# A change to a kernel

A Trainium2 kernel in raw Bass. Each change is traced through the code before it is run; then its result is given, and at the end why.

## The inputs

The reference program's inputs, by name, type and shape:

~~~text
x: float32 [4, 2048, 512]
ctx_1024: float32 [4, 77, 512]
mask_BxS2_bf0: bool [4, 77]
mask_BxS2_bk1: bool [4, 77]
g_xattn: float32 [2]
g_ffn: float32 [2]
L0_xattn_conv_w: float32 [4, 512, 512]
L0_xattn_conv_b: float32 [512]
L0_ffn_weight: float32 [512, 512]
L0_ffn_bias: float32 [512]
L1_xattn_U_w: float32 [512, 512]
L1_xattn_D_param: float32 [1, 512]
L1_ffn_Wr: float32 [512, 8]
L1_ffn_W1: float32 [8, 512, 2048]
L1_ffn_W2: float32 [8, 2048, 512]
~~~

## The kernel

This version passes the check below. Parts that the changes do not touch are left out, as marked.

~~~python
import math
from contextlib import ExitStack
import concourse.bass as bass
from concourse import mybir
F32 = mybir.dt.float32
F32R = mybir.dt.float32r
BF16 = mybir.dt.bfloat16
FP8 = mybir.dt.float8e4
I32 = mybir.dt.int32
U8 = mybir.dt.uint8
ALU = mybir.AluOpType
ACT = mybir.ActivationFunctionType
AX = mybir.AxisListType
P = 128
EPS = 1e-5
def ds(start, size):
    return bass.ds(start, size)
def flamingo_two_layers(nc, x, ctx, kmask, g_xattn, g_ffn, conv_w, conv_b, ffn_w, ffn_b, u_w, d_param,
                        wr, w1, w2, out):
    B, S, D = x.shape
    L = ctx.shape[1]
    E, _, F = w1.shape
    RATE = conv_w.shape[0]
    KB = D // P
    T = 4
    G = T * P
# ... lines 27 to 30 left out
    TC = (L - RATE) // RATE + 1
    CW = TC * RATE
    KEEP_A = HALF - TC
    BLK = 32
    NB = D // BLK
    CAP = int(1.25 * N / E)
    CT = CAP // P
    NC = E * CT
    CH = 2
# ... lines 40 to 42 left out
    MAXU = 2 * E
# ... lines 44 to 50 left out
    comp_d = nc.dram_tensor("comp_d", [B * TC, D], F32, kind="Internal").ap()
# ... lines 52 to 59 left out
    with top:
        def mem(stack):
            return lambda name, shape, dt: stack.enter_context(nc.sbuf_tensor(name, shape, dt))
        def sem(name):
            return top.enter_context(nc.semaphore(name))
# ... lines 65 to 70 left out
        bank = [top.enter_context(nc.psum_tensor(f"bank{i}", [P, 512], F32)) for i in range(8)]
# ... lines 72 to 80 left out
        def tb(name, shape, dt):
            size = math.prod(shape[1:]) * {F32: 4, F32R: 4, I32: 4, BF16: 2, FP8: 1}[dt]
            smalls_size[0] += -(-size // 32) * 32
            return tok.enter_context(nc.sbuf_tensor(name, shape, dt))
# ... lines 85 to 92 left out
        gbias = tb("gbias", [P, D], F32)
# ... lines 94 to 122 left out
        xs = tb("xs", [P, T, D], F32)
# ... lines 124 to 130 left out
        uw_hi = tb("uw_hi", [P, KB, D], F32R)
        uw_lo = tb("uw_lo", [P, KB, D], F32R)
        X = tb("X", [P, T * T, D], F32)
        LATE = NG - 2
        v_sd = sem("v_sd")
        s_xs, s_x, s_uq, s_cx, s_t, s_x3, s_y, s_slot = (sem("s_" + n) for n in ("xs", "x", "uq", "cx", "t", "x3", "y", "slot"))
        g_u, g_x1, g_xb, g_xd, g_y = (sem("g_" + n) for n in ("u", "x1", "xb", "xd", "y"))
        a_n1, a_bh, a_sq, a_ch, a_uh, a_st, a_al, a_th, a_tt, a_sd, a_re, a_mc, a_md, a_lt = (
            sem("a_" + n) for n in ("n1", "bh", "sq", "ch", "uh", "st", "al", "th", "tt", "sd", "re", "mc", "md", "lt"))
        p_bt, p_bm, p_ct, p_cu, p_cs, p_cr, p_ca, p_co, p_la, p_lb, p_dp, p_lt = (
            sem("p_" + n) for n in ("bt", "bm", "ct", "cu", "cs", "cr", "ca", "co", "la", "lb", "dp", "lt"))
# ... lines 142 to 146 left out
        LN = 2 * T + 1
# ... lines 148 to 159 left out
        def wait(eng, s, value):
            if isinstance(value, int) and value <= 0:
                assert value == 0
                return
            eng.wait_ge(s, value)
# ... lines 165 to 168 left out
        def groups(t):
            if not isinstance(t, int):
                return tuple(t - n if n else t for n in range(STAGES))
            return tuple(t - n if 0 <= t - n < NG else None for n in range(STAGES))
        def pipeline(eng, body, first, end=STEPS):
# ... lines 174 to 180 left out
        with setup:
            st = mem(setup)
            cw_b = st("cw_b", [P, RATE // 2, KB, D], F32)
            wf = st("wf", [P, KB, D], F32)
            uf = st("uf", [P, KB, D], F32)
            xc = st("xc", [CW, B, D], F32)
            us, umean, unm = st("us", [P, KB], F32), st("umean", [P, KB], F32), st("unm", [P, KB], F32)
            onesr = st("onesr", [P, P], F32R)
            wr_c = st("wr_c", [P, KB, E], F32)
            cwf = st("cwf", [L, B, E], F32)
            g_raw = st("g_raw", [P, 4], F32)
            fb_raw = st("fb_raw", [P, D], F32)
            cb_raw = st("cb_raw", [P, D], F32)
            dp = st("dp", [P, KB], F32)
            km = st("km", [L, B], U8)
# ... lines 196 to 201 stand in the diff
            comp = X[0:B * TC, 3 * T, :]
            xcT = X[:, 2 * T:3 * T - 1, :].rearrange("p t d -> p (t d)")[:, 0:KB * B * CW].rearrange("p (k c) -> p k c", k=KB)
            wq8 = X[:, 3 * T - 1, :].bitcast(FP8).rearrange("p (k d) -> p k d", k=KB)
            slot0 = st("slot0", [P, NC, 2], F32)
            wab = st("wab", [P, KB * NB], F32)
            wsc = st("wsc", [P, KB * NB], F32)
            win = st("win", [P, KB * NB], F32)
            xst = st("xst", [CW, B, 6], F32)
            xmv = st("xmv", [CW, B, 2], F32)
            xln = st("xln", [CW, B], F32)
            xrs = st("xrs", [CW, B], F32)
            cx = st("cx", [L, B, D], F32)
            cxT_hi = st("cxT_hi", [P, KB, B * L], F32R)
            cxT_lo = st("cxT_lo", [P, KB, B * L], F32R)
            uqf = X[:, 3 * T + 1:4 * T, :].rearrange("p t d -> p (t d)")[:, 0:KB * B * L].rearrange("p (k l) -> p k l", k=KB)
            cx_hl = st("cx_hl", [L, B, 2, D], F32R)
            uq_hl = st("uq_hl", [P, B, 2, KB, L], F32R)
            l_gate, l_bias, l_small, l_wf, l_uf, l_cx, l_xc, l_wr = (
                sem("l_" + n) for n in ("gate", "bias", "small", "wf", "uf", "cx", "xc", "wr"))
            l_cw = [sem(f"l_cw{r}") for r in range(RATE)]
            k_pool, k_gates, k_dve = sem("k_pool"), sem("k_gates"), sem("k_dve")
            k_wdq, k_cxlo = sem("k_wdq"), sem("k_cxlo")
            k_pe, k_act = sem("k_pe"), sem("k_act")
            w_init, w_comp, w_uq, w_cx = sem("w_init"), sem("w_comp"), sem("w_uq"), sem("w_cx")
            CXP = 6
# ... lines 227 to 244 stand in the diff
                       for n, at in enumerate(banks)}
            bank_of.update({"comp": 7, "keysum": 7, "wrsum": 7, "anyk": 7, "cwr": 5})
            POOL_STEPS = 14
            def cx_width(n):
                return (min(CXP * n + CXP, KB * B) - CXP * n) * L
            def cx_turned(t, n):
                return t[:, :, :].rearrange("p k c -> p (k c)")[:, CXP * n * L:CXP * n * L + cx_width(n)]
            wr_total = bank[bank_of["wrsum"]][:, 320:320 + E]
            any_total = bank[bank_of["anyk"]][:, 352:352 + B]
            cwr_bank = bank[bank_of["cwr"]][0:L, 384:384 + B * 2 * E].rearrange("l (b w) -> l b w", b=B)
        x2T_hi = tb("x2T_hi", [P, KB, G], F32R)
        x2T_lo = tb("x2T_lo", [P, KB, G], F32R)
        up_hi = tb("up_hi", [P, KB, G], F32R)
        up_lo = tb("up_lo", [P, KB, G], F32R)
# ... lines 259 to 265 left out
        uq = tb("uq", [P, 2, KB, L], F32R)
# ... lines 267 to 286 left out
        def scratch(n):
            at = taken[0]
# ... lines 289 to 296 left out
        before = scratch((E + 1) * E)
# ... lines 298 to 308 left out
        with exp:
# ... lines 310 to 345 left out
            u_T, u_ih, u_il, u_m1, u_h = (sem("u_" + n) for n in ("T", "ih", "il", "m1", "h"))
# ... lines 347 to 360 left out
            def expert_units(eng, e):
                begin = load(eng, unit_first[:, ds(e, 1)], MAXU)
                end = load(eng, unit_first[:, ds(e + 1, 1)], MAXU, 1)
# ... lines 364 to 381 left out
            def experts_on_gpsimd(pool, last_y):
# ... lines 383 to 397 left out
                def chunk_inputs(c):
                    at = load(pool, chunk_col[:, ds(c, 1)], NC - CH)
# ... lines 400 to 404 left out
                def unit_inputs(u):
                    at = load(pool, unit_col[:, ds(u, 1)], NC - 1)
# ... lines 407 to 410 left out
                def unit(u):
# ... lines 412 to 419 left out
                    at = load(pool, unit_col[:, ds(u, 1)], NC - 1)
# ... lines 421 to 425 left out
                def chunk(c):
# ... lines 427 to 435 left out
                    at = load(pool, chunk_col[:, ds(c, 1)], NC - CH)
# ... lines 437 to 456 left out
                with pool.Fori(0, E - 1) as e:
                    begin, end = expert_units(pool, e)
# ... lines 459 to 465 left out
                begin, end = expert_units(pool, E - 1)
# ... lines 467 to 484 left out
            def experts_on_scalar(act):
# ... lines 486 to 549 left out
                def experts():
# ... lines 551 to 561 left out
                    begin, end = expert_units(act, 0)
# ... lines 563 to 569 left out
                    with act.Fori(1, E - 1) as e:
                        begin, end = expert_units(act, e)
# ... lines 572 to 577 left out
                    begin, end = expert_units(act, E - 1)
# ... lines 579 to 584 left out
            def experts_on_tensor(pe):
# ... lines 586 to 598 left out
                def unit(e, u, c):
# ... lines 600 to 629 left out
                    opening = c is None
# ... lines 631 to 685 left out
                begin, end = expert_units(pe, 0)
# ... lines 687 to 695 left out
                with pe.Fori(1, E - 1) as e:
                    begin, end = expert_units(pe, e)
# ... lines 698 to 703 left out
                begin, end = expert_units(pe, E - 1)
# ... lines 705 to 709 left out
            def experts_on_vector(dve):
                def chunk_inputs(c):
                    for i in range(CH):
                        dve.wait_ge(e_ih, c * CH + i + 1)
                        dve.tensor_tensor(inT_lo[:, :, i * P:i * P + P], tbk[i][:, :].rearrange("p (k c) -> p k c", k=KB),
                                          inT_hi[:, :, i * P:i * P + P].bitcast(F32), ALU.subtract).then_inc(e_il, 1)
                def unit_inputs(u):
                    dve.wait_ge(u_ih, u + 1)
                    dve.tensor_tensor(uT_lo[:, :, :], unit_tb[:, :].rearrange("p (k c) -> p k c", k=KB),
                                      uT_hi[:, :, :].bitcast(F32), ALU.subtract).then_inc(u_il, 1)
                def split_w2(e, f):
                    dve.wait_ge(e_h2, e * FB + f + 1)
                    dve.tensor_tensor(w2_lo[:, f, :], w2_block(f), w2_hi[:, f, :].bitcast(F32),
                                      ALU.subtract).then_inc(e_split[f % RING], 1)
                LAG = BEHIND + 2
                def opening_chunk(u):
                    for i in range(CH):
                        dve.wait_ge(o_ih, u * CH + i + 1)
                        dve.tensor_tensor(inT_lo[:, :, i * P:i * P + P], acc[i][:, :].rearrange("p (k c) -> p k c", k=KB),
                                          inT_hi[:, :, i * P:i * P + P].bitcast(F32), ALU.subtract).then_inc(o_il, 1)
                def unit(u, opening=False):
                    def turned(q):
                        dve.wait_ge(u_hh, u * NF + q + 1)
                        dve.tensor_tensor(huT_lo[:, q % 2, :, :],
                                          turned_bank[q % 2][:, :].rearrange("p (f c) -> p f c", f=FQ),
                                          huT_hi[:, q % 2, :, :].bitcast(F32), ALU.subtract).then_inc(u_hl, 1)
# ... lines 736 to 745 left out
                    dve.scalar_tensor_tensor(out=obu[:, :], in0=unit_acc[:, :], scalar=gpu[:, 0:1], in1=xgu[:, :],
                                             op0=ALU.mult, op1=ALU.add).then_inc(u_out, 1)
# ... lines 748 to 766 left out
                def first_low(which, f):
                    fs = slice(f * P, f * P + P)
                    if which == 1:
                        dve.wait_ge(e_h1, f + 1)
                        dve.wait_ge(p_cs, NG)
                        dve.tensor_tensor(w1_lo[:, :, fs], w1_block(f), w1_hi[:, :, fs].bitcast(F32),
                                          ALU.subtract).then_inc(e_split[f % RING], 1)
# ... lines 774 to 780 left out
                def experts():
# ... lines 782 to 791 left out
                    begin, end = expert_units(dve, 0)
# ... lines 793 to 800 left out
                    with dve.Fori(1, E - 1) as e:
                        begin, end = expert_units(dve, e)
# ... lines 803 to 808 left out
                    begin, end = expert_units(dve, E - 1)
                    with dve.Fori(begin, end) as u:
# ... lines 811 to 817 left out
        @block.sync
        def _(sp):
            def rows(r0, n):
                return xf[ds(r0, n), :]
            def load_group(b, q):
# ... lines 823 to 839 stand in the diff
                    wait(sp, v_x3, T * (g - 3))
                    settled(sp)
                sp.dma_start(X[:, q * T:q * T + T, :], rows(r, G).rearrange("(j p) d -> p j d", p=P)).then_inc(s_x, 16)
            def load_keys(b):
                wait(sp, p_cs, NQ * b)
                settled(sp)
                sp.dma_start(uq[:, :, :, :].bitcast(F32).rearrange("p w k l -> p (w k l)"),
# ... lines 847 to 863 left out
            def load_taps(r):
                half_r = (cw_a, cw_b)[r // (RATE // 2)]
                sp.dma_start(half_r[:, r % (RATE // 2), :, :], cwv[r, :, :, :]).then_inc(l_cw[r], 16)
# ... lines 867 to 871 left out
            sp.dma_start(wf[:, :, :], ffn_w.rearrange("(k p) i -> p k i", p=P)).then_inc(l_wf, 16)
# ... lines 873 to 877 left out
            for l0, l1 in ((0, P // 2), (P // 2, L)):
                sp.dma_start(cx[l0:l1, :, :], ctx[:, l0:l1, :].rearrange("b l d -> l b d")).then_inc(l_cx, 16)
            with nc.allow_non_contiguous_dma(reason="small transposed loads"):
                sp.dma_start(dp[:, :], d_param.rearrange("o (k p) -> p (o k)", p=P)).then_inc(l_small, 16)
                sp.dma_start(km[:, :], kmask.rearrange("b l -> l b")).then_inc(l_small, 16)
            sp.dma_start(wr_sb[:, :, :], wr.rearrange("(k p) e -> p k e", p=P)).then_inc(l_wr, 16)
            sp.wait_ge(k_dve, dve_at["zero"])
# ... lines 885 to 889 left out
            sp.wait_ge(k_dve, dve_at["comp"])
            for r0, r1 in ((0, P // 2), (P // 2, B * TC)):
                sp.dma_start(comp_d[r0:r1, :], X[r0:r1, 3 * T, :]).then_inc(w_comp, 16)
# ... lines 893 to 896 left out
            sp.wait_ge(k_act, act_at[f"cxhi{B - 1}"])
            sp.dma_start(cx_d.rearrange("b l c -> l b c"),
                         cx_hl[:, :, :, :].bitcast(F32).rearrange("l b w d -> l b (w d)")).then_inc(w_cx, 16)
            sp.wait_ge(k_act, act_at[f"uqhi{KB - 1}"])
            sp.wait_ge(k_dve, dve_at[f"uqlo{KB - 1}"])
            sp.dma_start(uq_d.rearrange("b p c -> p b c"),
                         uq_hl[:, :, :, :, :].bitcast(F32).rearrange("p b w k l -> p b (w k l)")).then_inc(w_uq, 16)
# ... lines 904 to 921 left out
        def _(pool):
# ... lines 923 to 929 left out
            def y_of(g):
# ... lines 931 to 933 left out
                for j in range(T):
                    pool.tensor_scalar(y[:, j:j + 1, :], x3[:, ds((g % 2) * T + j, 1), :], y_sc[:, j:j + 1], y_nb[:, j:j + 1],
                                       ALU.mult, ALU.add).then_inc(g_y, 1)
            def body(z, a, b, c, d, e, beside=None):
                if a is not None:
                    r = (a % T) * T
                    wait(pool, s_x, 16 * (a + 1))
                    wait(pool, g_u, T * (a + 1))
                    settled(pool)
                    for j in range(T):
                        pool.tensor_tensor(X[:, ds(r + j, 1), :], X[:, ds(r + j, 1), :], xs[:, j:j + 1, :],
                                           ALU.add).then_inc(g_x1, 1)
                if beside is not None:
                    beside()
                if e is not None:
                    if e < NG - 1:
                        y_of(e)
                    scatter_slots(e)
                if a is not None:
                    wait(pool, v_q, T * (a + 1))
                    settled(pool)
                    for j in range(T):
                        pool.tensor_tensor(n1[:, j, :].rearrange("p (n c) -> p n c", c=BLK),
                                           q8[:, j, :].rearrange("p (n c) -> p n c", c=BLK),
                                           s64[:, j, :].unsqueeze(2).to_broadcast([P, NB, BLK]),
                                           ALU.mult).then_inc(g_xd, 1)
                    wait(pool, a_n1, T * (a + 1))
                    wait(pool, g_x1, T * (a + 1))
                    settled(pool)
                    for j in range(T):
                        pool.tensor_tensor(X[:, ds(r + j, 1), :], X[:, ds(r + j, 1), :],
                                           gbias[:, :].unsqueeze(1), ALU.add).then_inc(g_xb, 1)
                if z is not None:
                    wait(pool, v_ln["a"], (LN + 2) * (z + 1))
                    settled(pool)
                    for j in range(T):
                        pool.tensor_scalar(xs[:, j, :], xs[:, j, :], a_sc[:, j:j + 1], ln["a"][3][:, j:j + 1],
                                           ALU.mult, ALU.add).then_inc(g_u, 1)
# ... lines 972 to 1024 left out
        def _(act):
# ... lines 1026 to 1032 left out
            def normed(kind, dst, src, s):
                for j in range(T):
                    act.activation(dst[:, j, :], src(j), ACT.Identity, bias=ln[kind][3][:, j:j + 1],
                                   scale=ln[kind][2][:, j:j + 1]).then_inc(s, 1)
            def squares(x, g, total, nm, sq, s, added, told, spare):
                wait(act, added, T * (g + 1))
                act.activation(nm[:, :], total[:, :], ACT.Copy, scale=-1.0 / D).then_inc(told, 1)
# ... lines 1040 to 1045 left out
            def rstd_of_squares(kind, g, sq, s, rs):
                wait(act, s, T * (g + 1))
                act.activation(lv[kind][:, :], sq[:, :], ACT.Ln, bias=eps[:, :], scale=1.0 / D).then_inc(a_rs[kind], 1)
                wait(act, a_rs[kind], 2 * g + 1)
                settled(act)
                act.activation(rs, lv[kind][:, :], ACT.Exp, scale=-0.5).then_inc(a_rs[kind], 1)
            def rstd_late(g):
# ... lines 1053 to 1055 left out
                act.activation(rs_d[:, :], lv["d"][:, :], ACT.Exp, scale=-0.5).then_inc(a_rs["d"], 1)
            def late(g):
                return isinstance(g, int) and g >= LATE
            def body(z, a, b, c, d, e, beside=(None, None)):
# ... lines 1060 to 1064 left out
                def up(h):
# ... lines 1066 to 1070 left out
                    act.activation(up_hi[:, h, :], u_banks[h % 2][:, :], ACT.Relu).then_inc(a_uh, 1)
                def quantised_hi(j):
# ... lines 1073 to 1077 left out
                    act.activation(xdT_hi[:, :, j * P:j * P + P],
                                   q_banks[j % 2][:, :].rearrange("p (k i) -> p k i", k=KB), ACT.Copy).then_inc(a_bh, 1)
                def second_hi(j):
# ... lines 1081 to 1086 left out
                    act.activation(x2T_hi[:, :, j * P:j * P + P],
                                   x_banks[j][:, :].rearrange("p (k i) -> p k i", k=KB), ACT.Copy).then_inc(a_ch, 1)
# ... lines 1089 to 1091 left out
                if d is not None:
                    wait(act, v_sm, 3 * d + 2)
                    settled(act)
                    for j in range(T):
                        act.activation(al[:, j, :], p_sc[:, j, :], ACT.Exp, bias=nbx[:, j:j + 1],
                                       scale=rs_c[:, ds((d % T) * T + j, 1)], accum_out=ssm[:, j:j + 1]).then_inc(a_al, 1)
                if final(d):
                    chances()
                if d is not None:
# ... lines 1101 to 1103 left out
                    act.activation(alT_hi[:, :], b_s[0:L, :], ACT.Copy).then_inc(a_th, 1)
# ... lines 1105 to 1111 left out
                if e is not None:
# ... lines 1113 to 1115 left out
                    for j in range(T):
                        act.activation(tt[:, j, :], x3[:, ds(xe + j, 1), :], ACT.Identity, bias=nb_d[:, j:j + 1],
                                       scale=rs_d[:, j:j + 1]).then_inc(a_tt, 1)
                    wait(act, a_tt, T * (e + 1))
                    act.dma_start(t_d[ds(er, G), :].rearrange("(j p) e -> p j e", p=P), tt[:, :, :]).then_inc(s_t, 16)
# ... lines 1121 to 1129 left out
                if e is not None:
                    wait(act, g_y, T * (e + 1))
                    act.dma_start(of[ds(er, G), :].rearrange("(j p) e -> p j e", p=P), y[:, :, :]).then_inc(s_y, 16)
# ... lines 1133 to 1141 left out
                if b is not None:
                    rstd_of_squares("c", b, sq_c, a_sq, rs_c[:, ds((b % T) * T, T)])
                if c is not None:
                    wait(act, p_lt, c + 1)
                    wait(act, p_la, c)
                    act.activation(lT[:, :], p_lT, ACT.Copy).then_inc(a_lt, 1)
# ... lines 1148 to 1154 stand in the diff
                    rstd("a", z)
                up(3)
                quantised_hi(2)
                quantised_hi(3)
                if beside[1] is not None:
                    beside[1]()
                if z is not None and opening:
# ... lines 1162 to 1164 left out
                if c is not None:
                    wait(act, p_cs, c + 1)
                    wait(act, p_cr, c)
                    act.activation(sT[:, :], b_s[0:L, :], ACT.Identity, bias=maskb[:, ds(c, 1)]).then_inc(a_st, 1)
# ... lines 1169 to 1182 left out
            act.wait_ge(k_dve, dve_at[f"xmv{B - 1}"])
            act.activation(xln[:, :], xmv[:, :, 1], ACT.Ln, bias=eps[0:CW, :]).then_inc(k_act, 1)
            act.wait_ge(k_act, act_at["xln"])
            act.activation(xrs[:, :], xln[:, :], ACT.Exp, scale=-0.5).then_inc(k_act, 1)
            body(*groups(0))
            act.wait_ge(ready, 1)
            act.activation(onesr[:, :], onesf[:, :], ACT.Copy).then_inc(k_act, 1)
            act.wait_ge(l_uf, 16)
            for k in range(KB):
                act.activation(uf[:, k, :], uf[:, k, :], ACT.Copy, accum_out=us[:, k:k + 1]).then_inc(k_act, 1)
            act.wait_ge(k_act, act_at[f"us{KB - 1}"])
            act.activation(unm[:, :], us[:, :], ACT.Copy, scale=-1.0 / D).then_inc(k_act, 1)
            act.activation(umean[:, :], us[:, :], ACT.Copy, scale=1.0 / D).then_inc(k_act, 1)
            act.wait_ge(k_act, act_at["unm"])
            def centred_and_linear():
                for k in range(KB):
                    act.wait_ge(k_pe, pe_at[f"wd{k}"])
                    act.activation(wd_hi[:, k, :], bank[bank_of[f"wd{k}"]][:, :], ACT.Copy).then_inc(k_act, 1)
                for k in range(KB):
                    act.activation(uf[:, k, :], uf[:, k, :], ACT.Identity, bias=unm[:, k:k + 1]).then_inc(k_act, 1)
                act.wait_ge(k_pe, pe_at["comp"])
            def projection_high():
                for k in range(KB):
                    act.wait_ge(k_pe, pe_at[f"uw{k}"])
                    act.activation(uw_hi[:, k, :], bank[bank_of[f"uw{k}"]][:, :], ACT.Copy).then_inc(k_act, 1)
            body(*groups(1), beside=(centred_and_linear, projection_high))
            for n in range(CXN):
                act.wait_ge(k_pe, pe_at[f"cxT{n}"])
                act.activation(cx_turned(cxT_hi, n), bank[bank_of[f"cxT{n}"]][:, 0:cx_width(n)], ACT.Copy).then_inc(k_act, 1)
# ... lines 1212 to 1222 stand in the diff
            body(*groups(3))
            act.wait_ge(k_dve, dve_at["cwf"])
            act.activation(cwr[:, :, 0:E], cwf[:, :, :], ACT.Copy).then_inc(k_act, 1)
            pipeline(act, body, 4)
            experts()
        @block.tensor
        def _(pe):
# ... lines 1230 to 1239 left out
            def body(z, a, b, c, d, e, beside=None):
# ... lines 1241 to 1271 left out
                def logits(k):
                    if k == 0 and b is not None:
                        wait(pe, v_x2, T * b + 3)
                    if k == 0 and c == 0:
                        wait(pe, k_dve, dve_at["wrlo"])
# ... lines 1277 to 1308 left out
                def turn_second(j):
# ... lines 1310 to 1312 left out
                    if j == 0 and isinstance(b, int) and b < 2:
                        wait(pe, k_dve, dve_at[("uqf3", "cwf")[b]])
# ... lines 1315 to 1382 left out
                if c is not None:
# ... lines 1384 to 1387 left out
                    product(b_s[0:L, :], [term for h in range(KB) for term in
                                          split_terms(uq[:, 0, h, :], uq[:, 1, h, :], up_hi[:, h, :], up_lo[:, h, :])]
                            ).then_inc(p_cs, 1)
            def transposes(step, pieces):
                for dst, src in pieces:
                    last = pe.transpose(bank[bank_of[step]][:, dst], src, ident[0:src.shape[0], 0:src.shape[0]])
                last.then_inc(k_pe, 1)
            pe.wait_ge(k_pool, POOL_STEPS)
            pe.wait_ge(ready, 1)
            pe.wait_ge(k_dve, dve_at[f"xn{B - 1}"])
            for k in range(KB):
                if k >= 2:
                    pe.wait_ge(k_dve, dve_at[f"xcT{k - 2}"])
# ... lines 1401 to 1416 stand in the diff
                    pe.wait_ge(k_dve, dve_at["comp"])
                transposes(f"uw{k}", [(slice(h * P, h * P + P), uf[:, h, k * P:k * P + P]) for h in range(KB)])
            pe.wait_ge(k_dve, dve_at["wd1"])
            body(*groups(1))
            pe.wait_ge(l_cx, 32)
            for n in range(CXN):
                pe.wait_ge(k_dve, dve_at[("wd2", "wd3", "uw0")[n]])
                transposes(f"cxT{n}", [(slice((i - CXP * n) * L, (i - CXP * n) * L + L), cx[:, i % B, i // B * P:i // B * P + P])
                                       for i in range(CXP * n, min(CXP * n + CXP, KB * B))])
            def keys():
                pe.wait_ge(k_act, act_at["onesr"])
                pe.wait_ge(k_dve, dve_at[f"cxT{CXN - 1}"])
                for k in range(KB):
                    for c in (cxT_hi, cxT_lo):
                        last = pe.matmul(bank[bank_of["keysum"]][:, 0:B * L], onesr[:, :], c[:, k, :],
                                         start=(k == 0 and c is cxT_hi), stop=(k == KB - 1 and c is cxT_lo))
                last.then_inc(k_pe, 1)
# ... lines 1434 to 1437 left out
                last.then_inc(k_pe, 1)
                pe.matmul(any_total, onesf[0:L, :], kfree[:, :], start=True, stop=True, skip_group_check=True).then_inc(k_pe, 1)
                for h in range(KB):
# ... lines 1441 to 1445 left out
                    last.then_inc(k_pe, 1)
            def context_logits():
# ... lines 1448 to 1453 left out
                last.then_inc(k_pe, 1)
            body(*groups(2), beside=keys)
            body(*groups(3), beside=context_logits)
            pe.wait_ge(k_dve, dve_at["cwlo"])
# ... lines 1458 to 1463 left out
            pe.matmul(bank[0][:, 0:E], onesc, counts[:, :], start=True, stop=True).then_inc(c_tot, 1)
            experts_on_tensor(pe)
        @block.vector
        def _(dve):
# ... lines 1468 to 1481 left out
            def shift(kind, g):
# ... lines 1483 to 1486 left out
            def slots_of(g):
                wait(dve, v_pp, 7 * g + 2)
                dve.tensor_scalar(over[:, :], pos[:, :], float(CAP), float(1 << 20), ALU.is_gt, ALU.mult).then_inc(v_pp, 1)
                dve.tensor_scalar(posi[:, :], pos[:, :], -1.0, None, ALU.add).then_inc(v_pp, 1)
                dve.scalar_tensor_tensor(out=fl1[:, :], in0=rwm[:, :], scalar=-float(CT * P), in1=pos[:, :],
                                         op0=ALU.mult, op1=ALU.add).then_inc(v_pp, 1)
                wait(dve, v_pp, 7 * g + 5)
                dve.scalar_tensor_tensor(out=fl2[:, :], in0=fl1[:, :], scalar=1.0 / P, in1=over[:, :],
                                         op0=ALU.mult, op1=ALU.add).then_inc(v_pp, 1)
                dve.tensor_scalar(posm[:, :], posi[:, :], P - 1, None, ALU.bitwise_and).then_inc(v_pp, 1)
                wait(dve, v_pp, 7 * g + 7)
                dve.scalar_tensor_tensor(out=fl1[:, :], in0=posm[:, :], scalar=NC - 1.0 / P, in1=fl2[:, :],
                                         op0=ALU.mult, op1=ALU.add).then_inc(v_fl, 1)
# ... lines 1500 to 1502 left out
                wait(dve, v_tok, g)
                dve.tensor_scalar(pay[:, :, 1], rp[:, :], gates[:, 3:4], None, ALU.mult).then_inc(v_pay, 1)
                dve.tensor_copy(pay[:, :, 0].bitcast(I32), tokid[:, :]).then_inc(v_pay, 1)
                dve.tensor_scalar(flat[:, :], fl1[:, :], float(E * CT) - 1.0 / P, None, ALU.add).then_inc(v_flat, 1)
                wait(dve, v_pay, 2 * g + 2)
# ... lines 1508 to 1514 stand in the diff
                    return X[:, ds((g % T) * T + j, 1), :]
                def add_linear(j):
                    if b is None:
                        return
                    wait(dve, g_xb, T * b + j + 1)
                    if j == 0:
                        wait(dve, a_mc, b)
                    wait(dve, p_bm, T * b + j + 1)
                    xb = tile_of(b, j).rearrange("p o d -> p (o d)")
                    dve.scalar_tensor_tensor(out=xb, in0=l_banks[j % 2][:, :], scalar=gates[:, 2:3], in1=xb,
                                             op0=ALU.mult, op1=ALU.add, accum_out=sum_c[:, j:j + 1]).then_inc(v_x2, 1)
                def add_attention(j):
                    if d is None:
                        return
                    if j == 0:
                        wait(dve, v_scf, d + 1)
                        wait(dve, a_md, min(d, LATE) if isinstance(d, int) else d)
# ... lines 1532 to 1536 left out
                    dve.scalar_tensor_tensor(out=x3[:, ds((d % 2) * T + j, 1), :].rearrange("p o d -> p (o d)"),
                                             in0=o_banks[j % 2][:, :], scalar=scf[:, j:j + 1], in1=xb,
                                             op0=ALU.mult, op1=ALU.add, accum_out=sum_d[:, j:j + 1]).then_inc(v_x3, 1)
                def positions():
# ... lines 1541 to 1545 left out
                    dve.tensor_reduce(pos[:, :], rpe[:, :, :], AX.X, ALU.add).then_inc(v_pp, 1)
# ... lines 1547 to 1552 left out
                def scale_of_y():
# ... lines 1554 to 1563 left out
                    dve.tensor_scalar(y_sc[:, :], rs_d[:, :], gates[:, 3:4], 1.0, ALU.mult, ALU.add).then_inc(v_ys, 1)
                    wait(dve, v_ys, 3 * e + 1)
                    dve.tensor_scalar(y_nb[:, :], nb_d[:, :], gates[:, 3:4], None, ALU.mult).then_inc(v_ys, 1)
                def routed():
# ... lines 1568 to 1570 left out
                    dve.tensor_reduce(rsum[:, :], re_[:, :, :], AX.X, ALU.add).then_inc(v_re, 1)
# ... lines 1572 to 1585 left out
                def up_rest(h):
# ... lines 1587 to 1591 left out
                    dve.scalar_tensor_tensor(out=up_lo[:, h, :], in0=u_banks[h % 2][:, :], scalar=0.0,
                                             in1=up_hi[:, h, :].bitcast(F32), op0=ALU.max, op1=ALU.subtract
                                             ).then_inc(v_ul, 1)
                def turned_rest(banks, hi, lo, g, j, ready_hi, s):
                    if g is None:
                        return
                    wait(dve, ready_hi, T * g + j + 1)
                    dve.tensor_tensor(lo[:, :, j * P:j * P + P], banks[j % len(banks)][:, :].rearrange("p (k i) -> p k i", k=KB),
                                      hi[:, :, j * P:j * P + P].bitcast(F32), ALU.subtract).then_inc(s, 1)
# ... lines 1601 to 1607 stand in the diff
                        return
                    _, mv, rs, nb = ln["a"]
                    s, at = v_ln["a"], (LN + 2) * z + 2 * T
                    rz = (z % T) * T
                    wait(dve, a_rs["a"], 2 * (z + 1))
                    settled(dve)
# ... lines 1614 to 1616 left out
                    wait(dve, s, at + 1)
                    dve.tensor_tensor(a_sc[:, :], a_m[:, :], ng[:, ds(rz, T)], ALU.add).then_inc(s, 1)
# ... lines 1619 to 1627 left out
                                             op0=ALU.mult, op1=ALU.mult).then_inc(v_sm, 1)
                if final(c):
                    positions()
                if final(d):
                    scaled_logits()
                    scale_of_y()
# ... lines 1634 to 1642 stand in the diff
                    scaled_logits()
                if d is not None:
                    wait(dve, a_th, d + 1)
                    dve.tensor_tensor(alT_lo[:, :], b_s[0:L, :], alT_hi[:, :].bitcast(F32), ALU.subtract).then_inc(v_tl, 1)
                    wait(dve, a_al, T * (d + 1))
                    dve.reciprocal(srd[:, :], ssm[:, :]).then_inc(v_sm, 1)
# ... lines 1649 to 1654 left out
                add_linear(2)
# ... lines 1656 to 1688 left out
                up_rest(1)
                add_attention(3)
                late_stats(3)
                if final(d):
                    late_means()
                    dve.memset(onesc, 1.0).then_inc(c_one, 1)
# ... lines 1695 to 1703 stand in the diff
                turned_rest(q_banks, xdT_hi, xdT_lo, a, 1, a_bh, v_bl)
                up_rest(2)
                if not opening:
                    first_scale()
# ... lines 1708 to 1713 stand in the diff
                for j in range(T):
                    turned_rest(x_banks, x2T_hi, x2T_lo, b, j, a_ch, v_cl)
                if d is not None:
                    wait(dve, p_lb, d + 1)
                    if c is not None:
                        wait(dve, p_la, c + 1)
# ... lines 1720 to 1722 left out
                    dve.tensor_reduce(lg[:, :, :], lq[:, :, :, :].rearrange("p j w e -> p j e w"), AX.X,
                                      ALU.add).then_inc(v_r, 1)
# ... lines 1725 to 1729 left out
                if d is not None:
# ... lines 1731 to 1733 left out
                    dve.tensor_tensor(rd[:, :, :], lg[:, :, :], per_expert(rmx), ALU.subtract).then_inc(v_r, 1)
# ... lines 1735 to 1745 left out
                    dve.tensor_reduce(ohs[:, :], oh[:, :, :].rearrange("p j e -> p e j"), AX.X, ALU.add).then_inc(v_r, 1)
                    wait(dve, v_r, 7 * d + 7)
                    wait(dve, v_oh, 3 * d + 2)
                    dve.tensor_tensor(counts[:, :], counts[:, :], ohs[:, :], ALU.add).then_inc(v_oh, 1)
# ... lines 1750 to 1754 left out
            def step(name, instruction):
                instruction.then_inc(k_dve, 1)
                done[0] += 1
                assert dve_at[name] == done[0], name
            def after(name):
                dve.wait_ge(k_dve, dve_at[name])
            def low_part(name, lo, hi):
                dve.wait_ge(k_act, act_at[name])
                step(name, dve.tensor_tensor(lo, bank[bank_of[name]][:, 0:lo.shape[1]], hi.bitcast(F32), ALU.subtract))
# ... lines 1764 to 1770 left out
            dve.wait_ge(k_act, act_at["xrs"])
# ... lines 1772 to 1780 left out
            for k in range(KB):
                dve.wait_ge(k_pe, pe_at[f"xcT{k}"])
# ... lines 1783 to 1785 left out
            wblocks = wf[:, :, :].rearrange("p k (n c) -> p (k n) c", c=BLK)
            step("wab", dve.tensor_reduce(wab[:, :], wblocks, AX.X, ALU.max, apply_absolute_value=True))
            after("wab")
            step("wsc", dve.tensor_scalar(wsc[:, :], wab[:, :], 64 / 7.5, 64e-30, ALU.mult, ALU.max))
            after("wsc")
            step("win", dve.reciprocal(win[:, :], wsc[:, :]))
            after("win")
            bc = lambda a: a[:, :].unsqueeze(2).to_broadcast([P, KB * NB, BLK])
            q8w = wq8[:, :, :].rearrange("p k (n c) -> p (k n) c", c=BLK)
            step("wq8", dve.tensor_tensor(q8w, wblocks, bc(win), ALU.mult, saturate=False))
            def compressed_and_linear():
                dve.wait_ge(l_bias, 32)
                step("gbias", dve.tensor_scalar(gbias[:, :], fb_raw[:, :], gates[:, 2:3], None, ALU.mult))
                dve.wait_ge(k_pe, pe_at["comp"])
# ... lines 1800 to 1831 stand in the diff
            after("anyk")
            step("anyi", dve.reciprocal(anyi[:, :], anyk[:, :]))
            after("anyi")
            step("anyr", dve.tensor_tensor(anyr[:, :], anyk[:, :], anyi[:, :], ALU.mult))
            after("anyr")
            step("gx", dve.tensor_scalar(gx[:, :].rearrange("p (b q) -> p b q", b=B),
                                         anyr[:, :].unsqueeze(2).to_broadcast([P, B, NQ]), gates[:, 1:2], None, ALU.mult))
            step("kbias", dve.scalar_tensor_tensor(out=kmf[:, :], in0=kmf[:, :], scalar=-1e30, in1=anyr[0:L, :],
                                                   op0=ALU.mult, op1=ALU.mult))
            after("kbias")
            step("maskb", dve.tensor_copy(maskb[:, :].rearrange("l (b q) -> l b q", b=B),
                                          kmf[:, :].unsqueeze(2).to_broadcast([L, B, NQ])))
# ... lines 1844 to 1850 stand in the diff
            n = [0]
            def chain(instruction):
                instruction.then_inc(c_v, 1)
                n[0] += 1
                dve.wait_ge(c_v, n[0])
            dve.wait_ge(c_tot, 1)
            by = lambda v, n: v.rearrange("o (a b) -> o a b", b=n)
            chain(dve.tensor_copy(tot, bank[0][0:1, 0:E]))
# ... lines 1859 to 1862 left out
            chain(dve.tensor_reduce(odd, tiles_over[:, :, 0:KT - 1:2], AX.X, ALU.add))
            chain(dve.tensor_reduce(even, tiles_over[:, :, 1:KT - 1:2], AX.X, ALU.add))
# ... lines 1865 to 1931 left out
~~~

## The check

Each version is built for the chip and then run in the instruction-level simulator with its race detector on. The run must end, and the outputs must be finite and agree with the reference within bounds. A version can fail by a data race, a semaphore race, a deadlock, NaN or inf, wrong values, a read of memory that it has not written, or a refusal by the build. The simulator fills memory that was never written with NaN and refuses most reads of bytes that still belong to an earlier tile.

## Change 1, to the kernel above

~~~diff
--- before.py
+++ after.py
@@ -196,6 +196,7 @@
             kmf = st("kmf", [L, B], F32)
             kfree = st("kfree", [L, B], F32)
             onesf = st("onesf", [P, P], F32)
+            keysum = st("keysum", [P, B * L], F32)
             anyk = st("anyk", [P, B], F32)
             anyi = st("anyi", [P, B], F32)
             anyr = st("anyr", [P, B], F32)
@@ -227,18 +228,18 @@
             CXN = -(-KB * B // CXP)
             DVE_STEPS = ["zero", *[f"xst{b}" for b in range(B)], *[f"xmv{b}" for b in range(B)],
                          *[f"xn{b}" for b in range(B)], "nmask", "ng", "mg", *[f"xcT{k}" for k in range(KB)],
-                         "wab", "wsc", "win", "wq8", "gbias", "comp", *[f"wd{k}" for k in range(KB)], "kmf", "kfree",
-                         *[f"uw{k}" for k in range(KB)], *[f"cxT{n}" for n in range(CXN)],
-                         *[f"uq{w}{k}" for k in range(KB) for w in "maf"], "wrc", *[f"uqlo{k}" for k in range(KB)],
+                         "wab", "wsc", "win", "wq8", "gbias", "comp", *[f"wd{k}" for k in range(KB)], "uw0", "kmf", "kfree",
+                         *[f"uw{k}" for k in range(1, KB)], *[f"cxT{n}" for n in range(CXN)],
+                         *[f"uqf{k}" for k in range(KB)], "wrc", *[f"uqlo{k}" for k in range(KB)],
                          "wrlo", "anyk", "anyi", "anyr", "gx", "kbias", "maskb", "cwf", "cwlo"]
             dve_at = {n: i + 1 for i, n in enumerate(DVE_STEPS)}
-            PE_STEPS = [*[f"xcT{k}" for k in range(KB)], *[f"wd{k}" for k in range(KB)], "comp",
+            PE_STEPS = [*[f"xcT{k}" for k in range(KB)], "comp", *[f"wd{k}" for k in range(KB)],
                         *[f"uw{k}" for k in range(KB)], *[f"cxT{n}" for n in range(CXN)],
                         "keysum", "wrsum", "anyk", *[f"uq{k}" for k in range(KB)], "cwr"]
             pe_at = {n: i + 1 for i, n in enumerate(PE_STEPS)}
             ACT_STEPS = ["xln", "xrs", "onesr", *[f"us{k}" for k in range(KB)], "unm", "umean", *[f"wd{k}" for k in range(KB)],
                          *[f"uc{k}" for k in range(KB)], *[f"uw{k}" for k in range(KB)], *[f"cxT{n}" for n in range(CXN)],
-                         *[f"cxhi{b}" for b in range(B)], *[f"uqhi{k}" for k in range(KB)], "wrhi", "cwhi"]
+                         *[f"cxhi{b}" for b in range(B)], "keysum", *[f"uqr{k}" for k in range(KB)], *[f"uqhi{k}" for k in range(KB)], "wrhi", "cwhi"]
             act_at = {n: i + 1 for i, n in enumerate(ACT_STEPS)}
             bank_of = {f"{name}{n}": at for name, banks in
                        (("xcT", (1, 2, 1, 2)), ("wd", (1, 2, 6, 0)), ("uw", (3, 4, 5, 7)), ("cxT", (6, 0, 3)), ("uq", (4, 5, 6, 0)))
@@ -823,17 +824,19 @@
                 g = b * NQ + q
                 r = b * S + q * G
                 shift = TC if q < 2 else L
-                wait(sp, s_xs, 48 * g)
+                wait(sp, s_xs, 80 * g)
                 settled(sp)
                 wait(sp, g_x1, T * g)
                 settled(sp)
                 sp.dma_start(xs[:, 0:T - 1, :],
                              rows(r + shift, G - P).rearrange("(j p) d -> p j d", p=P)).then_inc(s_xs, 16)
                 m = {1: KEEP_A - (HALF - P), 3: (S - L) - (S - P)}.get(q, P // 2)
-                sp.dma_start(xs[0:m, T - 1, :], rows(r + shift + G - P, m)).then_inc(s_xs, 16)
-                rest = {1: comp_d[ds(b * TC, TC), :], 3: ctx.rearrange("b l d -> (b l) d")[ds(b * L, L), :]}
-                sp.dma_start(xs[m:P, T - 1, :],
-                             rest.get(q, None) if q in rest else rows(r + shift + G - P + m, P - m)).then_inc(s_xs, 16)
+                m0, m1 = m // 16 * 16 - 16 * (m % 16 == 0), m + (P - m) // 16 * 16 - 16 * ((P - m) % 16 == 0)
+                last_rows = lambda at, n: rows(r + shift + G - P + at, n)
+                rest = {1: lambda at, n: comp_d[ds(b * TC + at - m, n), :],
+                        3: lambda at, n: ctx.rearrange("b l d -> (b l) d")[ds(b * L + at - m, n), :]}.get(q, last_rows)
+                for at, end, source in ((0, m0, last_rows), (m0, m, last_rows), (m, m1, rest), (m1, P, rest)):
+                    sp.dma_start(xs[at:end, T - 1, :], source(at, end - at)).then_inc(s_xs, 16)
                 wait(sp, s_x, 16 * g)
                 settled(sp)
                 if not isinstance(g, int) or g >= T:
@@ -1148,7 +1151,7 @@
                 up(2)
                 if beside[0] is not None:
                     beside[0]()
-                opening = isinstance(a, int) and a == 0
+                opening = isinstance(a, int) and a < 2
                 quantised_hi(0)
                 quantised_hi(1)
                 if z is not None and not opening:
@@ -1212,11 +1215,19 @@
             act.wait_ge(l_cx, 32)
             for b in range(B):
                 act.activation(cx_hl[:, b, 0, :], cx[:, b, :], ACT.Copy).then_inc(k_act, 1)
-            body(*groups(2))
+            def key_sums():
+                act.wait_ge(k_pe, pe_at["keysum"])
+                act.activation(keysum[:, :], bank[bank_of["keysum"]][:, 0:B * L], ACT.Copy).then_inc(k_act, 1)
+            def keys_of_context():
+                for k in range(KB):
+                    act.wait_ge(k_dve, dve_at[f"uqf{k}"])
+                    act.activation(uqf[:, k, :], uqf[:, k, :], ACT.Relu).then_inc(k_act, 1)
+            body(*groups(2), beside=(key_sums, keys_of_context))
+            act.wait_ge(k_act, act_at[f"uqr{KB - 1}"])
+            act.wait_ge(l_small, 32)
             for k in range(KB):
-                act.wait_ge(k_dve, dve_at[f"uqf{k}"])
                 act.activation(uq_hl[:, :, 0, k, :], uqf[:, k, :].rearrange("p (b l) -> p b l", b=B),
-                               ACT.Copy).then_inc(k_act, 1)
+                               ACT.Identity, scale=dp[:, k:k + 1]).then_inc(k_act, 1)
             act.wait_ge(k_dve, dve_at["wrc"])
             act.activation(wr_hl[:, :, 0:E], wr_c[:, :, :], ACT.Copy).then_inc(k_act, 1)
             act.wait_ge(w_init, 48)
@@ -1401,16 +1412,15 @@
                 transposes(f"xcT{k}", [(slice(b * CW, b * CW + CW), xc[:, b, k * P:k * P + P]) for b in range(B)])
             pe.wait_ge(k_dve, dve_at["xcT3"])
             for r in range(RATE):
-                if r == RATE - 1:
-                    pe.wait_ge(k_wdq, KB)
-                    for k in range(KB):
-                        transposes(f"wd{k}", [(slice(n * P, n * P + P), wf[:, n, k * P:k * P + P]) for n in range(KB)])
                 pe.wait_ge(l_cw[r], 16)
                 half_r = (cw_a, cw_b)[r // (RATE // 2)]
                 for k in range(KB):
                     last = pe.matmul(bank[7][0:B * TC, :], xcT[:, k, r:B * CW:RATE], half_r[:, r % (RATE // 2), k, :],
                                      start=(r == 0 and k == 0), stop=(r == RATE - 1 and k == KB - 1))
             last.then_inc(k_pe, 1)
+            pe.wait_ge(k_wdq, KB)
+            for k in range(KB):
+                transposes(f"wd{k}", [(slice(n * P, n * P + P), wf[:, n, k * P:k * P + P]) for n in range(KB)])
             pe.wait_ge(k_act, act_at[f"uc{KB - 1}"])
             for k in range(KB):
                 if k == KB - 1:
@@ -1508,7 +1518,7 @@
                 dve.tensor_scalar(tokid[:, :], tokid[:, :], float(G), None, ALU.add).then_inc(v_tok, 1)
             def late(g):
                 return isinstance(g, int) and g >= LATE
-            def body(z, a, b, c, d, e, beside=None):
+            def body(z, a, b, c, d, e, beside=(None, None)):
                 per_expert = lambda v, n=E: v[:, :].unsqueeze(2).to_broadcast([P, T, n])
                 parts_at = lambda at: lq[:, :, at:at + 2, :].rearrange("p j w e -> p j (w e)")
                 def tile_of(g, j):
@@ -1601,7 +1611,7 @@
                 def first_moments():
                     if z is None:
                         return
-                    wait(dve, s_xs, 48 * (z + 1))
+                    wait(dve, s_xs, 80 * (z + 1))
                     moments("a", z, lambda j: xs[:, j, :])
                 def first_scale():
                     if z is None:
@@ -1634,9 +1644,13 @@
                     positions()
                     routed()
                 add_linear(0)
+                filling = isinstance(b, int) and b == 0
+                if filling:
+                    add_linear(1)
                 if a is not None:
                     moments("b", a, lambda j: tile_of(a, j), g_x1)
-                add_linear(1)
+                if not filling:
+                    add_linear(1)
                 if a is not None:
                     shift("b", a)
                 if not final(d):
@@ -1695,9 +1709,9 @@
                 if final(c):
                     for f in range(2):
                         low(2, f)
-                if beside is not None:
-                    beside()
-                opening = isinstance(a, int) and a == 0
+                if beside[0] is not None:
+                    beside[0]()
+                opening = isinstance(a, int) and a < 2
                 if not opening:
                     first_moments()
                 turned_rest(q_banks, xdT_hi, xdT_lo, a, 0, a_bh, v_bl)
@@ -1708,6 +1722,8 @@
                 up_rest(3)
                 turned_rest(q_banks, xdT_hi, xdT_lo, a, 2, a_bh, v_bl)
                 turned_rest(q_banks, xdT_hi, xdT_lo, a, 3, a_bh, v_bl)
+                if beside[1] is not None:
+                    beside[1]()
                 if opening:
                     first_moments()
                     first_scale()
@@ -1800,32 +1816,34 @@
                 step("comp", dve.tensor_tensor(comp, bank[7][0:B * TC, :], cb_raw[0:B * TC, :], ALU.add))
                 for k in range(KB):
                     low_part(f"wd{k}", wd_lo[:, k, :], wd_hi[:, k, :])
-            body(*groups(1), beside=compressed_and_linear)
+            def first_projection():
+                low_part("uw0", uw_lo[:, 0, :], uw_hi[:, 0, :])
+            body(*groups(1), beside=(compressed_and_linear, first_projection))
             dve.wait_ge(l_small, 32)
             step("kmf", dve.tensor_copy(kmf[:, :], km[:, :]))
             after("kmf")
             step("kfree", dve.tensor_scalar(kfree[:, :], kmf[:, :], -1.0, 1.0, ALU.mult, ALU.add))
-            for k in range(KB):
+            for k in range(1, KB):
                 low_part(f"uw{k}", uw_lo[:, k, :], uw_hi[:, k, :])
             for n in range(CXN):
                 low_part(f"cxT{n}", cx_turned(cxT_lo, n), cx_turned(cxT_hi, n))
             def keys():
                 for h in range(KB):
                     dve.wait_ge(k_pe, pe_at[f"uq{h}"])
-                    step(f"uqm{h}", dve.tensor_scalar(uqf[:, h, :], bank[bank_of["keysum"]][:, 0:B * L], umean[:, h:h + 1],
-                                                      None, ALU.mult))
-                    after(f"uqm{h}")
-                    step(f"uqa{h}", dve.tensor_tensor(uqf[:, h, :], bank[bank_of[f"uq{h}"]][:, 0:B * L], uqf[:, h, :], ALU.add))
-                    after(f"uqa{h}")
-                    step(f"uqf{h}", dve.tensor_scalar(uqf[:, h, :], uqf[:, h, :], 0.0, dp[:, h:h + 1], ALU.max, ALU.mult))
+                    if h == 0:
+                        dve.wait_ge(k_act, act_at["keysum"])
+                    step(f"uqf{h}", dve.scalar_tensor_tensor(out=uqf[:, h, :], in0=keysum[:, :], scalar=umean[:, h:h + 1],
+                                                             in1=bank[bank_of[f"uq{h}"]][:, 0:B * L],
+                                                             op0=ALU.mult, op1=ALU.add))
                 step("wrc", dve.scalar_tensor_tensor(out=wr_c[:, :, :], in0=wr_total.unsqueeze(1).to_broadcast([P, KB, E]),
                                                      scalar=-1.0 / D, in1=wr_sb[:, :, :], op0=ALU.mult, op1=ALU.add))
-            body(*groups(2), beside=keys)
+            body(*groups(2), beside=(keys, None))
             for h in range(KB):
                 dve.wait_ge(k_act, act_at[f"uqhi{h}"])
-                step(f"uqlo{h}", dve.tensor_tensor(uq_hl[:, :, 1, h, :],
-                                                   uqf[:, h, :].rearrange("p (b l) -> p b l", b=B),
-                                                   uq_hl[:, :, 0, h, :].bitcast(F32), ALU.subtract))
+                step(f"uqlo{h}", dve.scalar_tensor_tensor(out=uq_hl[:, :, 1, h, :],
+                                                          in0=uqf[:, h, :].rearrange("p (b l) -> p b l", b=B),
+                                                          scalar=dp[:, h:h + 1], in1=uq_hl[:, :, 0, h, :].bitcast(F32),
+                                                          op0=ALU.mult, op1=ALU.subtract))
             dve.wait_ge(k_act, act_at["wrhi"])
             step("wrlo", dve.tensor_tensor(wr_hl[:, :, E:2 * E], wr_c[:, :, :], wr_hl[:, :, 0:E].bitcast(F32), ALU.subtract))
             step("anyk", dve.tensor_scalar(anyk[:, :], any_total, 1.0, None, ALU.min))
@@ -1844,7 +1862,7 @@
             def context_logits():
                 dve.wait_ge(k_pe, pe_at["cwr"])
                 step("cwf", dve.tensor_reduce(cwf[:, :, :], cwr_bank.rearrange("l b (w e) -> l b e w", w=2), AX.X, ALU.add))
-            body(*groups(3), beside=context_logits)
+            body(*groups(3), beside=(context_logits, None))
             dve.wait_ge(k_act, act_at["cwhi"])
             step("cwlo", dve.tensor_tensor(cwr[:, :, E:2 * E], cwf[:, :, :], cwr[:, :, 0:E].bitcast(F32), ALU.subtract))
             pipeline(dve, body, 4)
~~~

### Trace

1. Diff in order.
   - `keysum`, an SBUF F32 [P, B*L], is added.
   - `DVE_STEPS` moves "uw0" ahead of "kmf" and drops the `uqm`/`uqa` steps.
   - `PE_STEPS` moves "comp" ahead of the wd steps.
   - `ACT_STEPS` gains "keysum" and `uqr{k}`.
   - `load_group` now issues five loads, so `s_xs` counts by 80.
   - `opening` becomes `a < 2` on ACT and on DVE.
   - ACT gets `key_sums` and `keys_of_context`, and the high part takes `scale=dp`.
   - PE runs the wd transposes after the last tap.
   - DVE gets a two-part `beside`, `filling`, `first_projection`, fused `uqf` and fused `uqlo`.

2. `load_group`. Are all four pieces non-empty and complete?
   - The banks bound L: 6L must fit 512 columns, and B*L must stay below column 320. The split at P // 2 makes L larger than 64.
   - For a plain q, m = 64, so m0 = 64 - 16 = 48 and m1 = 64 + 64 - 16 = 112. The pieces are 0:48, 48:64, 64:112 and 112:128.
   - For q = 3, taking L = 77 as an example, m = 51, m0 = 48 and m1 = 51 + 64 = 115. All pieces are non-empty.
   - For q = 1, m = P - TC. With TC = 19 as an example, m = 109, m0 = 96 and m1 = 125.
   - Sources: `comp_d[ds(b * TC + at - m, n)]` starts at b*TC when at = m. The ctx form does the same, and `last_rows` adds `at`, as the old `+ m` did.
   - Count: 1 + 4 loads of 16 make 80. The issuing side waits `80 * g` and DVE waits `80 * (z + 1)`. Each is the full count of everything issued so far, as the Trainium skill's DMA page requires of a completion wait. This place holds.

3. PE reorder. The counts are xcT 1..4, comp 5, wd 6..9, then uw 10..13.
   - The code issues the tap matmuls with `last.then_inc(k_pe, 1)` and then four `transposes(f"wd{k}", ...)`, so list and code agree.
   - Banks: comp uses bank 7 and wd uses 1, 2, 6, 0. Banks 1 and 2 held xcT, and `pe.wait_ge(k_dve, dve_at["xcT3"])` covers their readers.
   - uw3 writes bank 7 only after `dve_at["comp"]`.
   - ACT's closing `act.wait_ge(k_pe, pe_at["comp"])` is already met once wd3 is. comp no longer waits for `k_wdq`, so one edge is removed and no cycle is added.

4. uw0 on DVE inside body 1. Does the order match, and can it block?
   - `first_projection` runs in `beside[1]`, after wd3 and before kmf, which matches `DVE_STEPS`.
   - It waits `act_at["uw0"]`. ACT reaches that in its own `beside[1]`, after `quantised_hi(3)`, and PE issued the uw transposes before `body(*groups(1))`.
   - DVE's preceding `turned_rest` calls need only `a_bh`, which ACT gives earlier. No cycle appears.

5. `opening` for a = 1, in body 2.
   - DVE moves the moments of z = 2 after `beside[1]`, which is None there.
   - ACT runs its opening-only code for z after `beside[1]`, that is after `keys_of_context`, which needs the uqf steps from DVE's `beside[0]`.
   - DVE issues those before its moments, so ACT and DVE agree. Pool's use of `v_ln["a"]` comes last in its body.

6. `filling`, b = 0. `add_linear(1)` goes ahead of `moments("b", a, ...)`.
   - It waits `g_xb` 2 and `p_bm` 2. Could p_bm need those moments? `shift("b", a)` followed `add_linear(1)` before and still does, so nothing that needs the shifted statistics could stand ahead of p_bm.
   - No loop is seen in the printed lines.

7. Arithmetic of the keys.
   - Before: max(keysum * umean + uq, 0) * dp.
   - Now `uqf` = keysum * umean + bank. ACT applies Relu in place, hi = Identity with `scale=dp`, and lo = uqf * dp - hi. The values agree.
   - `scalar_tensor_tensor` has one PSUM input, since keysum is now in SBUF, so the Trainium skill's PSUM limit of one tensor input is kept.
   - `dp` is read after `act.wait_ge(l_small, 32)`, which is both small loads. DVE already waited for the same 32.
   - ACT order is cxhi, keysum, uqr0..3, uqhi0..3, which equals the list. `act.wait_ge(k_act, act_at["uqr3"])` orders Relu before the high part, and uqlo waits uqhi.
   - The DMA to `uq_d` still waits for uqhi3 and uqlo3.

8. Can `key_sums` deadlock?
   - ACT waits `pe_at["keysum"]` in its `beside[0]`. PE needs onesr and cxT2, both signalled before body 2 on their engines.
   - DVE's uqf0 waits uq0 and then ACT's keysum. No printed line of PE `keys` waits for uqf, and `turn_second` waits uqf3 for b = 0. Nothing printed closes a ring.

9. What does ACT read in `key_sums`, and who else touches it?
   - The lines are `act.wait_ge(k_pe, pe_at["keysum"])`, then the Copy from `bank[bank_of["keysum"]][:, 0:B * L]`. That is bank 7, all 128 partitions.
   - bank_of has "keysum": 7, "wrsum": 7, "anyk": 7. wr_total is bank 7 columns 320 on, and any_total is bank 7 columns 352 on.
   - PE order is keysum, wrsum, anyk, uq0..3. So keysum's count is 17, wrsum's is 18 and anyk's is 19, with CXN = 3 for B = 4.
   - ACT is released at 17, just as PE goes on to the wrsum matmuls and then `pe.matmul(any_total, onesf[0:L, :], ...)`. Both write bank 7 on all four quadrants.

10. Does any wait separate them?
    - The reader would have to wait for 19, or PE would have to wait for act_at["keysum"]. ACT waits 17 only.
    - "keysum" in `ACT_STEPS` is new. The printed any_total matmul has no wait before it, and the diff adds none in PE's `keys`. The four hidden lines 1434 to 1437 are unchanged, so none of them can name the new step.
    - In the old code the first reader of keysum was DVE, behind `dve.wait_ge(k_pe, pe_at["uq0"])`, count 20, after both later writers. The moved read lost that wait.
    - Do disjoint columns save it? The Trainium skill's PSUM page says no. Any two of PE, ACT and DVE in one bank and quadrant at once raise a collision, disjoint columns included. It reports wrong reads as well.
    - The kernel's own `wait(act, p_la, c)` before reading `p_lT` and `wait(act, p_cr, c)` before reading `b_s` are not guards of this kind: they count PE's reads of `lT` and `sT`, the SBUF outputs that those two activations write.

11. Other readers of bank 7. DVE's wrc reads wr_total after uq3, and DVE's uqf0 is held until ACT keysum, so DVE and ACT do not meet there. The exposed pair is only the ACT keysum copy against PE wrsum and anyk. ACT could arrive late and miss the overlap in time, but nothing orders the pair.

12. Weighing. The loads, step lists, reorder and arithmetic hold. One fault stands: an ACT read of bank 7 released before PE's last two writers of that bank. The forecast is that the race detector reports a PSUM bank conflict in body 2. The remaining doubt is whether the checker counts disjoint columns of one bank.

Verdict before the run: it fails with a data race (chance of passing: 17 in 100).

### Result

The version failed with a data race.

~~~text
PsumBankConflict: PSUM bank conflict (core 0): Activation READ(bank7) and the earlier PE WRITE(bank7) both use PSUM bank 7, partitions 0-31, and nothing orders them: the earlier instruction is PE instruction #157 and engine Activation is only synchronized with PE instructions through #152.
Prior Instruction I-4421 :  PE Matmult out=[dt.float32@bank7_set+352:[[512, 128], [1, 4]]] in=[dt.float32@kfree_set:[[4, 77], [1, 4]], dt.float32@onesf_set:[[128, 77], [1, 128]]] start_tensor_calc=True stop_tensor_calc=True tile_size=(128, 128) tile_position=(0, 0)  update:S[k_pe]++1
Current Instruction I-2308 : ACT Activation wait:S[k_pe]>=17 out=[dt.float32@keysum_set:[[308, 128], [1, 308]]] in=[dt.float32@bank7_set:[[512, 128], [1, 308]], 0, 1, 0] func=ActivationFunctionType.Copy  update:S[k_act]++1
~~~

## Trying a fix

Steps 9 and 10 found it. I-2308 is the `keysum` Copy, which waits for `k_pe` 17; I-4421 is the `any_total` matmul at bank 7 column 352, whose count is 19. The copy must wait for `anyk`, as that also covers `wrsum`.

~~~diff
--- before.py
+++ after.py
@@ -1217,5 +1217,5 @@
                 act.activation(cx_hl[:, b, 0, :], cx[:, b, :], ACT.Copy).then_inc(k_act, 1)
             def key_sums():
-                act.wait_ge(k_pe, pe_at["keysum"])
+                act.wait_ge(k_pe, pe_at["anyk"])
                 act.activation(keysum[:, :], bank[bank_of["keysum"]][:, 0:B * L], ACT.Copy).then_inc(k_act, 1)
             def keys_of_context():
~~~

Count 19 orders the copy after all three PE writers of bank 7 in PE's `keys`. DVE still waits for ACT's `keysum` before `uqf0`, so its later reads follow the copy. PE passes `anyk` without any printed wait on that copy, so no new ring appears. The remaining risk is a second fault hidden behind the first, likely in the delayed moments of `opening`, or in left-out waits around them. Chance of passing: 86 in 100.

The patched version passed the check.

The run confirms that no second fault shows in the simulator, so the risk that the forecast saw in `opening` did not come about; the patched version was not run on a chip. The patch cures the fault and keeps all of the change. It gives up only the overlap of the `keysum` copy with the `wrsum` and `any_total` matmuls.

## Why change 1 failed

The rule that decides the case is the one on the Trainium skill's PSUM page: guard by bank and quadrant, since accesses to disjoint columns still collide. Before the change the key sums were read on DVE behind the wait for `uq0`, which covered both later writers of the bank. On a chip, an actual overlap would raise `PSUM_COLLISION` and mostly return wrong data. Whether the timing would meet there is not run.

The trace in hindsight. The forecast was right, and steps 9 and 10 decided it. Step 2's example L = 77 is confirmed by the printed shapes. Step 10 used left-out lines soundly, since unchanged lines could not name the new ACT step. Steps 5 and 6 also lean on left-out lines; the patched version passing with those parts unchanged settles their deadlock doubts for the simulator. The closing doubt, whether disjoint columns of one bank count, is settled: they do.

To carry over. When a PSUM read moves to another engine or an earlier wait, list every access by another engine to the same bank and quadrant, disjoint columns included, and check that each is ordered with the read, for example by the read's new wait or by a wait on the other engine for the read.
